# A change to a kernel

A Trainium2 kernel in raw Bass. Each change is traced through the code before it is run; then its result is given, and at the end why.

## The inputs

From the reference program:

~~~python
kernel_name = 'mk_perceiver_d1_seqx_r2_4b3488'
~~~

The reference program's inputs, by name, type and shape:

~~~text
x: float32 [32, 64, 512]
ctx_1024: float32 [32, 1601, 512]
L0_xattn_w_sim: float32 [1536]
L0_xattn_b_sim: float32 [1]
L0_xattn_W_qv: float32 [2048, 512]
L0_xattn_b_qv: float32 [512]
L0_attn_Wq: float32 [512, 512]
L0_attn_bq: float32 [512]
L0_attn_Wk: float32 [512, 512]
L0_attn_bk: float32 [512]
L0_attn_Wv: float32 [512, 512]
L0_attn_bv: float32 [512]
L0_attn_Wm: float32 [512, 512]
L0_attn_bm: float32 [512]
L0_ffn_w_router: float32 [8, 512]
L0_ffn_w1_stack: float32 [8, 512, 512]
L0_ffn_w2_stack: float32 [8, 512, 512]
L0_ffn_ws1: float32 [1024, 512]
L0_ffn_ws2: float32 [512, 1024]
~~~

## The kernel

This version passes the check below. Parts that the changes do not touch are left out, as marked.

~~~python
from contextlib import ExitStack
import concourse.bass as bass
from concourse import mybir
F32 = mybir.dt.float32
I32 = mybir.dt.int32
U32 = mybir.dt.uint32
F32R = mybir.dt.float32r
ALU = mybir.AluOpType
ACT = mybir.ActivationFunctionType
AX = mybir.AxisListType.X
P = 128
B, S, D = 32, 64, 512
J = 1601
T = B * S // P
KD = D // P
# ... lines 16 to 24 left out
FS = 1024
KF = FS // P
E, F = 8, 512
GT = (2 * B * S) // P + E - 1
# ... lines 29 to 34 stand in the diff
EPS = 1e-5
SCALE = float(HD) ** 0.5
MASKED = -1.0e12
BIG = 3.0e38
def perceiver_layer(nc, x, ctx_n, ctx_t, w1, w23, b_sim, w_qv, b_qv, wq, wk, wv, wm, b_qk, bv, bm,
# ... lines 40 to 43 left out
    with ExitStack() as stack:
        def sb(name, shape, dt=F32):
            return stack.enter_context(nc.sbuf_tensor(name, shape, dt))
        def sem(name):
            return stack.enter_context(nc.semaphore(name))
# ... lines 49 to 54 left out
        row_a = sb("row_a", [P, D])
        row_b = sb("row_b", [P, D])
        w23c = sb("w23c", [P, 2, KD])
        bqkc = sb("bqkc", [P, 2, KD])
        bsim = sb("bsim", [P, 1])
# ... lines 60 to 78 left out
        ARENA = 42528
        SPLIT = 21 * KD * P * 2
        with nc.sbuf_tensor("arena", [P, ARENA + T * D], F32) as arena:
            pass
        with nc.sbuf_tensor("raw_weights", [P, 4, KD, D], F32) as raw_weights:
# ... lines 84 to 87 left out
        with nc.sbuf_tensor("raw_ws2", [P, KF, D], F32) as raw_ws2:
            pass
        split_ws2 = sb("split_ws2", [P, 2, KF, D], F32R)
        sb("arena_rest", [P, ARENA + T * D - WS - 2 * KF * D])
        X = arena[:, ARENA:].rearrange("p (t d) -> p t d", d=D)
        used = [0]
        def at(lo):
            used[0] = lo
# ... lines 96 to 114 left out
        w_qv_sb = carve(4 * KD, D)
# ... lines 116 to 118 left out
        hc = carve(D)
        hc2 = carve(D)
# ... lines 121 to 152 left out
        ws2_sb = carve(KF, D)
        ws2_p = split_ws2[:, 1], split_ws2[:, 0]
# ... lines 155 to 157 left out
        raw_ws1 = raw_weights[:, 0:2].rearrange("p a k d -> p (a k d)").rearrange("p (k n) -> p k n", n=FS)
        ws1_lo = as_split(carve(KD, FS))
        at(4 * KD * D + 2 * D)
        ws1_hi = as_split(carve(KD, FS))
        ws1_p = ws1_hi, ws1_lo
        shT_p = [as_split(carve(KF, 2 * P)) for _ in range(2)]
        h2T_p = [as_split(carve(KD, 2 * P)) for _ in range(2)]
        relu = [row_a[:, :], row_b[:, :]]
# ... lines 166 to 194 left out
        inter = row_a[:, :]
        h2_l = row_b[:, :]
        h2T_l = [xgT, interT]
        shT_l = [arena[:, lo:lo + KF * P].rearrange("p (k n) -> p k n", n=P)
                 for lo in (6 * KD * D, 6 * KD * D + 3 * D)]
        assert KF * P == 2 * D
# ... lines 201 to 207 left out
        def group_bank(p, g):
            return bank(5 if isinstance(p, int) and p == 0 and g == 2 else 1 + g)
# ... lines 210 to 216 stand in the diff
        rows_in = sem("rows_in")
        w1_in, w2_in, wr_in = (sem(n) for n in ("w1_in", "w2_in", "wr_in"))
        pool_step, consts_ready = sem("pool_step"), sem("consts_ready")
        pool_go = sem("pool_go")
        dve_step = sem("dve_step")
        stats_ready = sem("stats_ready")
        var_ready, std_ready, ln_ready = sem("var_ready"), sem("std_ready"), sem("ln_ready")
        hc_ready, c_ready, hc2_ready, xb_ready = (
            sem(n) for n in ("hc_ready", "c_ready", "hc2_ready", "xb_ready"))
# ... lines 226 to 253 left out
        ws1_split, ws2_split, wsl_in = sem("ws1_split"), sem("ws2_split"), sem("wsl_in")
        ws1_in, ws2_in = sem("ws1_in"), sem("ws2_in")
# ... lines 256 to 269 left out
        x_v = x.rearrange("(t p) d -> p t d", p=P)
        out_v = out.rearrange("(t p) d -> p t d", p=P)
        block = stack.enter_context(nc.Block())
# ... lines 273 to 283 stand in the diff
                        src = ctx_t[bass.ds(2 * t + h, 1), k].rearrange("o p n -> p (o n)")
                        sp.dma_start(ctxT[h][:, k, :], src).then_inc(ctxT_in[k], 16)
            def load_ctx_N(t, first):
                for q in range(NP):
                    if not first:
                        sp.wait_ge(pv_done, NP * t + (q + 1 - NP))
                    for h in range(2):
                        one = ctx_n[bass.ds(2 * t + h, 1)].rearrange("o j d -> (o j) d")
                        if q < NP - 1:
                            n = JM // (NP - 1)
                            main = one[0:JM * P].rearrange("(p c) d -> p c d", c=JM)
                            sp.dma_start(ctxN[h][:, n * q:n * (q + 1), :],
# ... lines 296 to 307 stand in the diff
                    sp.dma_start(X[:, TX:TY, :], x_v[:, TX:TY, :]).then_inc(x_in[0], 16)
# ... lines 309 to 314 stand in the diff
            sp.wait_ge(sim_done, KD * (T))
            for dst, src in zip(w_raw, (wq, wk, wv, wm)):
                sp.dma_start(dst, src.rearrange("(k p) n -> p k n", p=P)).then_inc(attnw_in, 16)
            sp.wait_ge(c_ready, T)
            sp.dma_start(row_a[:, :], bv.partition_broadcast(P)).then_inc(rows_in, 16)
            sp.wait_ge(xb_ready, T)
            sp.dma_start(row_b[:, :], bm.partition_broadcast(P)).then_inc(rows_in, 16)
            sp.wait_ge(feats_done, T)
            sp.dma_start(raw_ws2[:, :, :], ws2t.rearrange("(k p) n -> p k n", p=P)).then_inc(ws2_in, 16)
# ... lines 324 to 331 left out
            sp.dma_start(raw_ws1, ws1t.rearrange("(k p) n -> p k n", p=P)).then_inc(ws1_in, 16)
# ... lines 333 to 337 left out
            for i in range(2):
                r = slice(TH // 2 * i, TH // 2 * (i + 1))
                sp.wait_ge(x3_ready, TH // 2 * (i + 1))
                sp.dma_start(away[:, r, :], X[:, r, :]).then_inc(x3_out[i], 16)
# ... lines 342 to 371 left out
            for lo, hi, dst, src in ((1, 1 + KD, ws1_sb, ws1t), (1 + KD, 1 + KD + KF, ws2_sb, ws2t)):
                with sp.Fori(lo, hi) as n:
                    for i in range(2):
                        slots(2 * n + i, i)
                    k = bass.ds(n - lo, 1)
                    sp.dma_start(dst[:, k, :], src.rearrange("(k p) n -> p k n", p=P)[:, k, :]).then_inc(wsl_in, 16)
            with sp.Fori(1 + KD + KF, GP - 1) as n:
# ... lines 379 to 383 left out
            sp.dma_start(X[:, 0:TH, :], x3_away.rearrange("(t p) d -> p t d", p=P)).then_inc(x3_back, 16)
            with sp.Fori(0, T - 2) as t:
                sp.wait_ge(mix_ready, t + 1)
                sp.dma_start(out_v[:, bass.ds(t, 1), :], X[:, bass.ds(t, 1), :]).then_inc(out_sem, 16)
            for t in (T - 2, T - 1):
                sp.wait_ge(mix_ready, t + 1)
                sp.wait_ge(x3_ready, t + 1)
                sp.dma_start(out_v[:, t:t + 1, :], X[:, t:t + 1, :]).then_inc(out_sem, 16)
            sp.wait_ge(out_sem, 16 * T)
        @block.gpsimd
        def _(pool):
# ... lines 395 to 407 left out
                                    base=-S, pattern=[[-1, S]], channel_multiplier=1).then_inc(consts_ready, 1)
            def copies(t, first):
# ... lines 410 to 419 stand in the diff
            pool.wait_ge(pv_done, NP * (T))
            for i in range(2):
                nc.gpsimd.memset(Kbd[i], 0.0).then_inc(kbd_zero, 1)
            pool.wait_ge(feats_done, T)
# ... lines 424 to 445 stand in the diff
            nc.gpsimd.iota(iota_k, pattern=[[P, T]], base=0, channel_multiplier=0,
# ... lines 447 to 449 left out
            with pool.Fori(0, T // 2) as n:
                for i in range(2):
# ... lines 452 to 454 left out
                    pool.sem_inc(pool_go, 1)
# ... lines 456 to 461 left out
            def gather(n, i, first):
                if not first:
                    pool.wait_ge(mix_ready, 4 * (n - 1) + i + 1)
                    pool.sem_inc(pool_go, 1)
# ... lines 466 to 468 left out
                pool.sem_inc(pool_go, 1)
# ... lines 470 to 475 left out
            with pool.Fori(1, T // 4) as n:
# ... lines 477 to 479 left out
        def _(act):
            def copy(o, i):
                return nc.scalar.activation(o, i, ACT.Copy)
            def sqrt_of_var(s, lo=0, hi=T):
                act.wait_ge(var_ready, s + 1)
                nc.scalar.activation(var[:, lo:hi], var[:, lo:hi], ACT.Sqrt).then_inc(std_ready, 1)
# ... lines 486 to 492 left out
            def normed_copy(t, i, first=False):
                act.wait_ge(qT_ready, KD * (t + 1))
                if not first:
                    act.wait_ge(feats_done, t - 1)
                copy(F1[i].rearrange("p a b -> p (a b)"), bank(4)).then_inc(F1_ready, 1)
            def after_scores(t, i, first=False, more=True):
                for g in (0, 2):
                    act.wait_ge(et_done, 4 * t + g + 1)
                    if not first and g == 0:
# ... lines 502 to 508 stand in the diff
                for h in range(2):
                    r = slice(S * h, S * (h + 1))
                    nc.scalar.activation(bexp[r, :],
                                         bank(6)[r, S * h:S * (h + 1)], ACT.Exp, bias=nbmax[r, :],
                                         accum_out=bsum[r, :]).then_inc(bexp_ready, 1)
                nc.scalar.activation(ecol, smx, ACT.Exp, bias=nbmax).then_inc(bexp_ready, 1)
                if more:
                    normed_copy(t + 1, 1 - i, first)
            def attended_copy(t):
                act.wait_ge(hqT_done, t + 1)
                copy(F2.rearrange("p a b -> p (a b)"), bank(5)).then_inc(F2_ready, 1)
            def stage_a(t, i, more=True):
                attended_copy(t - 1)
                exp_scores(t, False)
                after_scores(t, i, more=more)
            sqrt_of_var(0, 0, 1)
# ... lines 525 to 533 stand in the diff
            stage_a(T - 2, 0)
            stage_a(T - 1, 1, more=False)
# ... lines 536 to 542 stand in the diff
            def h1_high(t, i, n):
                act.wait_ge(h1T_done, t + 1)
                if n is not None:
# ... lines 546 to 554 left out
            def keys(t, i, n, first):
# ... lines 556 to 558 left out
                for h in range(HG):
                    r = slice(HD * h, HD * (h + 1))
# ... lines 561 to 575 left out
            def stage_b(n, now, last, first=False, second=False, more=True):
                a = 2 * n
                if last:
                    pt_copy(a - 2, second)
                    exp_probs(a - 1, False)
                    attn_high(a - 2, 0, second)
                    pt_copy(a - 1, False)
                if now:
# ... lines 584 to 590 stand in the diff
                    h1_high(a + 2, 0, n + 1)
# ... lines 592 to 596 left out
            for i in range(1, 4):
# ... lines 598 to 604 stand in the diff
            def router(t, i, first, source=None):
# ... lines 606 to 609 left out
            stage_b(T // 2 - 1, True, True, more=False)
# ... lines 611 to 638 left out
            def shared(p, more=True):
                relu_of(p, 0)
                relu_of(p, 1)
                if more:
# ... lines 643 to 650 left out
            with act.Fori(3, TR // 2 - 1) as n:
                for i in range(2):
                    router(2 * n + i, i, False)
            for i in range(2):
# ... lines 655 to 661 stand in the diff
            relu_of(0, 2)
# ... lines 663 to 665 left out
            for t in range(TR, T):
# ... lines 667 to 673 left out
            with act.Fori(1, TA // 2 - 1) as p:
                shared(p)
            shared(TA // 2 - 1, more=False)
# ... lines 677 to 686 left out
            with act.Fori(1, GT) as g:
# ... lines 688 to 708 left out
        def _(dve):
# ... lines 710 to 715 left out
            def finish_norm(s, count, lo=0, hi=T):
                r = slice(lo, hi)
                dve.wait_ge(stats_ready, count)
                step(v.tensor_tensor(mean[:, r], stats[:, r, 1], stats[:, r, 4], ALU.add))
                step(v.tensor_scalar(mean[:, r], mean[:, r], 0.5, None, ALU.mult))
                step(v.tensor_tensor(dmean[:, r], stats[:, r, 1], stats[:, r, 4], ALU.subtract))
                step(v.tensor_tensor(dmean[:, r], dmean[:, r], dmean[:, r], ALU.mult))
                step(v.tensor_tensor(var[:, r], stats[:, r, 2], stats[:, r, 5], ALU.add))
                step(v.scalar_tensor_tensor(var[:, r], dmean[:, r], D / 4.0, var[:, r], ALU.mult, ALU.add))
                v.tensor_scalar(var[:, r], var[:, r], 1.0 / D, EPS, ALU.mult, ALU.add).then_inc(var_ready, 1)
                dve.wait_ge(std_ready, s + 1)
                step(v.reciprocal(rstd[:, r], var[:, r]))
                v.scalar_tensor_tensor(nmr[:, r], mean[:, r], -1.0, rstd[:, r], ALU.mult, ALU.mult
                                       ).then_inc(ln_ready, 1)
                dve.wait_ge(ln_ready, s + 1)
            def x_tile(t):
                return X[:, bass.ds(t, 1), :].rearrange("p o d -> p (o d)")
            def normed(o, t):
# ... lines 734 to 743 stand in the diff
                r = slice(S * h, S * (h + 1))
                step(v.memset(same_batch[r, r], 1.0))
            step(v.tensor_copy(causal[S:P, :], causal_b[S:P, :]))
            def norm_a(t, first):
                if not first:
# ... lines 749 to 754 stand in the diff
            def queries(t, first):
                dve.wait_ge(hcT_done, t + 1)
                if not first:
                    dve.wait_ge(sim_done, KD * (t))
                for k in range(KD):
                    v.tensor_scalar(qT[:, k, :], bank(4)[:, P * k:P * (k + 1)], w23c[:, 1, k:k + 1],
                                    w23c[:, 0, k:k + 1], ALU.mult, ALU.add).then_inc(qT_ready, 1)
            def maxima(t, first):
                dve.wait_ge(sim_done, KD * (t + 1))
                if not first:
                    dve.wait_ge(exp_done, t)
                    dve.wait_ge(bexp_ready, 3 * t)
                    dve.wait_ge(mxb_done, t)
                v.reduce_max(smax, ps[:, 0:4, :].rearrange("p a b -> p (a b)")[:, 0:J], AX).then_inc(max_ready, 1)
                dve.wait_ge(max_ready, t + 1)
                v.tensor_scalar(nsmax, smax, -1.0, None, ALU.mult).then_inc(nmax_ready, 1)
                dve.wait_ge(c_ready, t + 1)
                v.scalar_tensor_tensor(smx, smax, cdot, bsim[:, :], ALU.add, ALU.add).then_inc(smx_ready, 1)
                dve.wait_ge(smx_ready, t + 1)
                v.tensor_scalar(diag, ident[:, :], smx, None, ALU.mult).then_inc(diag_ready, 1)
            def batch_max(t, first):
                dve.wait_ge(mxb_done, t + 1)
                if not first:
                    dve.wait_ge(bexp_ready, 3 * t)
                for h in range(2):
                    r = slice(S * h, S * (h + 1))
                    v.reduce_max(bmax[r, :], bank(6)[r, S * h:S * (h + 1)], AX).then_inc(bmax_ready, 1)
                dve.wait_ge(bmax_ready, 2 * (t + 1))
                v.tensor_scalar(nbmax, bmax, -1.0, None, ALU.mult).then_inc(nbmax_ready, 1)
            def batch_weights(t, first):
                dve.wait_ge(bexp_ready, 3 * (t + 1))
                if not first:
                    dve.wait_ge(hb_done, t)
                v.reciprocal(brec, bsum).then_inc(brec_ready, 1)
                dve.wait_ge(brec_ready, t + 1)
                v.tensor_scalar(bmat, same_batch[:, :], ecol, brec, ALU.mult, ALU.mult).then_inc(bmat_ready, 1)
            def exp_copies(t, first):
                for g in (1, 3):
                    dve.wait_ge(et_done, 4 * t + g + 1)
                    if not first and g == 1:
                        dve.wait_ge(pv_done, NP * (t))
                    if g == 1:
                        v.tensor_copy(ET[:, 4:8, :].rearrange("p a b -> p (a b)"), bank(1)).then_inc(et_dve, 1)
                    else:
                        v.tensor_copy(ET[0:JT, JM, :], bank(3)[0:JT, 0:P]).then_inc(et_dve, 1)
            def attended(t, first):
                dve.wait_ge(exp_done, t + 1)
                v.reciprocal(rs, erow).then_inc(rs_ready, 1)
                dve.wait_ge(pv_done, NP * (t + 1))
                dve.wait_ge(rs_ready, t + 1)
                if not first:
                    dve.wait_ge(hqT_done, t)
                v.tensor_scalar(hq, bank(7), rs, None, ALU.mult).then_inc(hq_ready, 1)
            def features(t, i):
                dve.wait_ge(hb_done, t + 1)
                v.tensor_copy(hbar[:, :, :], bank(6).rearrange("p (k b s) -> p k b s", k=KD, b=2)[:, :, :, 0]
                              ).then_inc(hbar_ready, 1)
                dve.wait_ge(F1_ready, t + 1)
# ... lines 813 to 826 stand in the diff
            def other_chunks(t):
                for k in range(1, KD):
                    combined(t, k)
            def residual_a(t):
                dve.wait_ge(feats_done, t + 1)
                dve.wait_ge(xb_ready, t + 1)
# ... lines 833 to 844 stand in the diff
                    queries(t + 1, False)
                batch_weights(t, False)
                other_chunks(t - 1)
                residual_a(t - 1)
                if more:
# ... lines 850 to 877 stand in the diff
            stage_a(T - 2, 0)
            stage_a(T - 1, 1, more=False)
# ... lines 880 to 883 left out
            def low_part(o, src, high):
                return v.tensor_tensor(o, src.rearrange("p (k n) -> p k n", n=P), high.bitcast(F32), ALU.subtract)
            def h1_low(t, i):
                dve.wait_ge(h1hi_ready, t + 1)
                c = slice(P * i, P * (i + 1))
# ... lines 889 to 895 left out
                                       bqkc[:, row, 2 * j:2 * j + 2].unsqueeze(2).to_broadcast([P, 2, w]), ALU.add)
# ... lines 897 to 903 stand in the diff
            features(T - 1, (T - 1) % 2)
            combined(T - 1, 0)
            low_weights(0)
            other_chunks(T - 1)
            for i in range(2):
# ... lines 909 to 915 stand in the diff
                if not first:
# ... lines 917 to 923 left out
            def values(t, i, first):
# ... lines 925 to 927 left out
                for b in range(2):
                    rb = slice(S * b, S * (b + 1))
                    for e in range(2):
                        src = bank(3)[rb].rearrange("p (g e d) -> p g e d", e=2, d=HD)[:, :, e, :]
                        bias = row_a[rb].rearrange("p (g e d) -> p g e d", e=2, d=HD)[:, :, e, :]
                        v.tensor_tensor(Vbd[i][S * e:S * (e + 1), b, :, HD * e:HD * (e + 1)], src, bias,
                                        ALU.add).then_inc(vbd_ready, 1)
            def masked_scores(t, first):
# ... lines 936 to 944 left out
                v.tensor_tensor(sm, sm, rmax[:, :].unsqueeze(2).to_broadcast([P, H, S]), ALU.subtract
# ... lines 946 to 958 left out
            def residual_b(t):
# ... lines 960 to 963 left out
                row_stats(t).then_inc(stats_ready, 1)
            def stage_b(n, now, last, first=False, second=False, more=True):
# ... lines 966 to 976 left out
                if last:
                    attended_b(a - 2, second)
# ... lines 979 to 985 left out
                if second:
# ... lines 987 to 989 left out
                if more:
# ... lines 991 to 997 stand in the diff
                    attn_low(a - 1, 1)
# ... lines 999 to 1002 left out
                if more:
# ... lines 1004 to 1018 left out
            def norm_c(t, i, first=False):
                if not first:
# ... lines 1021 to 1027 stand in the diff
            stage_b(T // 2 - 1, True, True, more=False)
            masked_scores(T - 1, False)
# ... lines 1030 to 1048 left out
            for i in range(2):
                router(TR - 2 + i, i, False)
            assert TR == 12
# ... lines 1052 to 1056 left out
            def h2_low(p, i):
                dve.wait_ge(h2hi_ready, 2 * p + i + 1)
                c = slice(P * i, P * (i + 1))
# ... lines 1060 to 1063 left out
            def shared_low(p, g):
                dve.wait_ge(shhi_ready, 4 * p + g + 1)
                part = slice(2 * g, 2 * g + 2)
                dve.wait_ge(sq_ready, 4 * p + g + 1)
                v.tensor_tensor(shT_p[1][:, part, :].rearrange("p a b -> p (a b)"), relu[g % 2],
                                shT_p[0][:, part, :].rearrange("p a b -> p (a b)").bitcast(F32), ALU.subtract
                                ).then_inc(shlo_ready, 1)
            def residual_c(t, i):
                dve.wait_ge(shared_done, t + 1)
                v.tensor_tensor(x_tile(t), x_tile(t), bank(5 + i), ALU.add).then_inc(x3_ready, 1)
# ... lines 1074 to 1080 stand in the diff
            for i in range(2):
                norm_c(2 + i, i)
# ... lines 1083 to 1089 left out
            for i in range(2):
                router(TR + 2 + i, i, False)
# ... lines 1092 to 1099 left out
            def shared(p, more=True, norms=True, scatter=None):
                shared_start(p, more, norms)
                if scatter is not None:
                    scattered_norm(scatter)
                shared_rest(p)
                if scatter is not None:
                    scattered_norm(scatter + 1)
            def shared_start(p, more=True, norms=True):
                square(p, 0)
                square(p, 1)
                if more:
                    for i in range(2):
                        h2_low(p + 1, i)
                if norms:
# ... lines 1114 to 1133 left out
            v.tensor_tensor(pr2, lg[:, :, :], over_e(v0), ALU.subtract).then_inc(rexp_in, 1)
# ... lines 1135 to 1138 left out
            for probs, val, arg, onehot in ((pr, v0, e0, oh0), (pr2, v1, e1, oh1)):
                if probs is pr2:
# ... lines 1141 to 1171 left out
            while d < E:
                step(v.tensor_copy(b[:, 0:d], a[:, 0:d]))
                step(v.tensor_tensor(b[:, d:E], a[:, d:E], a[:, 0:E - d], ALU.add))
                a, b, d = b, (st1 if b is st0 else st0), 2 * d
            ends, first_tile = a, b
            step(v.tensor_tensor(first_tile, ends, nt, ALU.subtract))
            step(v.tensor_tensor(slotm, slotm, src, ALU.add))
            step(v.tensor_tensor(slotm, slotm, tot, ALU.subtract))
# ... lines 1180 to 1200 left out
            with dve.Fori(2, 4) as p:
                shared(p, scatter=2 * p - 2)
            shared(4, norms=False, scatter=6)
            shared_start(TA // 2 - 1, more=False, norms=False)
# ... lines 1205 to 1209 left out
            def experts(g, i, now, last, following=None):
                if following is not None:
# ... lines 1212 to 1224 left out
            with dve.Fori(1, GP - 1) as n:
# ... lines 1226 to 1274 left out
        def _(pe):
# ... lines 1276 to 1285 left out
            def normed_T(t, first):
                pe.wait_ge(hc_ready, t + 1)
                if not first:
                    pe.wait_ge(F1_ready, t)
                transposes(bank(4), hc).then_inc(hcT_done, 1)
            def batch_means(t):
                pe.wait_ge(bmat_ready, t + 1)
                pe.wait_ge(hc2_ready, t + 1)
# ... lines 1294 to 1305 stand in the diff
                    pe.wait_ge(et_dve, 2 * t)
                for k in range(KD):
                    pe.wait_ge(ctxT_in[k], 32 * (t + 1))
                    for n, (at_j, w) in enumerate(JB):
                        for h in range(2):
# ... lines 1311 to 1319 stand in the diff
                pe.wait_ge(F3_ready, t + 1)
                for k in range(KD):
                    mm(bank(5), F3[:, k, :], w_qv_sb[:, 2 * KD + k, :], start=False, stop=False)
            def combined_chunk(t, i, k):
                if k == 0:
                    pe.wait_ge(F1_ready, t + 1)
                pe.wait_ge(wc_ready, 2 * (KD * t + k + 1))
                for h in range(2):
                    r = slice(S * h, S * (h + 1))
                    last = mm(bank(5)[r, :], F1[i][:, k, r], Wc[:, h, :], start=False, stop=(k == KD - 1))
                if k < KD - 1:
                    last.then_inc(wc_used, 1)
                else:
                    last.then_inc(feats_done, 1)
            def spread_max(t, first=False):
                pe.wait_ge(diag_ready, t + 1)
                if not first:
                    pe.wait_ge(hbar_ready, t)
                mm(bank(6)[:, 0:P], ones[:, :], diag, start=True, stop=True).then_inc(mxb_done, 1)
            def exp_T(t):
                pe.wait_ge(exp_done, t + 1)
                for c in range(JC):
                    w = P if c < JM else JT
                    last = nc.tensor.transpose(bank(c // 4)[0:w, P * (c % 4):P * (c % 4 + 1)],
# ... lines 1344 to 1350 stand in the diff
                    w = P if c < JM else JT
                    if c == 0:
# ... lines 1353 to 1361 left out
                    for h in range(2):
                        last = mm(bank(7)[S * h:S * (h + 1), :], ET[0:w, c, S * h:S * (h + 1)], ctxN[h][0:w, c, :],
# ... lines 1364 to 1379 stand in the diff
                    normed_T(t + 1, False)
                attend(t, i)
                if more:
                    similarities(t + 1, False)
            normed_T(0, True)
# ... lines 1385 to 1395 stand in the diff
            stage_a(T - 1, 1, more=False)
            attended_T(T - 1, False)
            batch_means(T - 1)
            for i in range(2):
                normed_T_b(i, i)
            features(T - 1)
            for k in range(KD):
                combined_chunk(T - 1, 1, k)
            PASSES = ((0, 0), (0, 1), (1, 0))
            def split_rows(dst, lhs, rhs, arrived=None):
                n = lhs[0].shape[1]
                for k in range(n):
                    if arrived is not None:
                        arrived(k)
                    for i, (a, b) in enumerate(PASSES):
                        last = mm(dst, lhs[a][:, k, :], rhs[b][:, k, :],
                                  start=(k + i == 0), stop=(k == n - 1 and i == 2))
                return last
            def project(dst, w, j, tokens):
                for m in range(2):
                    c = slice(P * (2 * j + m), P * (2 * j + m + 1))
# ... lines 1417 to 1439 left out
            def project_out(t, i):
                pe.wait_ge(ahi_ready, t + 1)
                pe.wait_ge(alo_ready, t + 1)
                split_rows(bank(7), attnT[i], wm_p).then_inc(out_done, 1)
# ... lines 1444 to 1450 left out
            def project_v(i):
                split_rows(bank(3), [p[:, :, P * i:P * (i + 1)] for p in h1T], wv_p).then_inc(v_done, 1)
            def stage_b(n, now, last, first=False, second=False, more=True):
# ... lines 1454 to 1460 left out
                if last:
                    pe.wait_ge(p_ready, a - 1)
                    if not second:
# ... lines 1464 to 1519 left out
            stage_b(1, True, True, second=True)
            with pe.Fori(2, T // 2 - 1) as n:
                stage_b(n, True, True)
            stage_b(T // 2 - 1, True, True, more=False)
# ... lines 1524 to 1582 left out
            for i in range(2):
                router_T(TR - 2 + i, i, False)
                router(TR - 3 + i, 1 - i)
            router(TR - 1, 1)
            def shared_first(p, first=False, second=False):
                pe.wait_ge(h2hi_ready, 2 * (p + 1))
                pe.wait_ge(h2lo_ready, 2 * (p + 1))
                for g in range(KF // 2):
                    if not first:
                        pe.wait_ge(relu_ready, 4 * p + g - 3)
                    if (first or second) and g == 2:
                        pe.wait_ge(lg_read, 3 if second else 2)
                    project(group_bank(p, g), ws1_p, g, h2T_p).then_inc(sh_done, 1)
            def shared_second(p, i, first=False):
# ... lines 1597 to 1601 left out
                split_rows(bank(5 + i), [a[:, :, P * i:P * (i + 1)] for a in shT_p], ws2_p,
                           arrived if i == 0 else None).then_inc(shared_done, 1)
            def shared(p, second=False, more=True):
                shared_first(p)
                for i in range(2):
                    if more:
# ... lines 1608 to 1614 stand in the diff
            for t in range(TR, T):
                if t == TR + 1:
                    pe.wait_ge(relu_ready, 1)
                router_T(t, t % 2, False, late_bank[t % 2])
                if t == TR + 1:
                    pe.wait_ge(relu_ready, 3)
                if t > TR:
                    router(t - 1, 1 - t % 2)
            router(T - 1, 1)
            shared_first(1, second=True)
            pe.wait_ge(msk_ready, 1)
            flat = msk.rearrange("p a b -> p (a b)")
            mm(bank(6)[:, 0:T * E], earlier[:, :], flat, start=True, stop=True)
# ... lines 1628 to 1634 stand in the diff
            shared_second(0, 1, first=True)
            with pe.Fori(2, TA // 2 - 1) as p:
                shared(p)
            shared(TA // 2 - 1, more=False)
            def expert(g):
                return pe.value_load(eg_i[0:1, bass.ds(g, 1)], min_val=0, max_val=E - 1)
            def experts(g, now, last, second=False, between=None):
                if last:
                    pe.wait_ge(inter_ready, g)
                    if not second:
# ... lines 1645 to 1653 left out
                if between is not None:
                    between()
                if last:
                    e = expert(g - 1)
                    if second:
                        pe.wait_ge(w2_in, 96)
                    pe.wait_ge(iT_ready, g)
                    if not second:
# ... lines 1662 to 1673 left out
            experts(1, True, True, second=True)
            with pe.Fori(2, GT - 1) as g:
# ... lines 1676 to 1694 left out
            def first_of_last():
                pe.wait_ge(wsl_in, 16 * (KD + KF))
# ... lines 1697 to 1699 left out
            experts(GT - 1, True, True, between=lambda: last_T(0))
            experts(GT, False, True, between=first_of_last)
# ... lines 1702 to 1712 left out
def kernel(x, ctx_1024, L0_xattn_w_sim, L0_xattn_b_sim, L0_xattn_W_qv, L0_xattn_b_qv, L0_attn_Wq, L0_attn_bq,
# ... lines 1714 to 1726 left out
    ins = {
# ... lines 1728 to 1730 left out
        "w1": w_sim[0:D],
        "w23": np.stack([cols(w_sim[D:2 * D]), cols(w_sim[2 * D:])], axis=1),
# ... lines 1733 to 1752 left out
~~~

## The check

Each version is built for the chip and then run in the instruction-level simulator with its race detector on. The run must end, and the outputs must be finite and agree with the reference within bounds. A version can fail by a data race, a semaphore race, a deadlock, NaN or inf, wrong values, a read of memory that it has not written, or a refusal by the build. The simulator fills memory that was never written with NaN and refuses most reads of bytes that still belong to an earlier tile.

## Change 1, to the kernel above

~~~diff
--- before.py
+++ after.py
@@ -29,6 +29,7 @@
 GP = GT // 2
 TR = T - 4
 TX = 7
+TW = 3
 TY = (TX + T) // 2
 TA = 3 * T // 4
 TH = T // 2
@@ -210,7 +211,7 @@
         def logits(g):
             return bank(3 + 2 * (g % 2))
         x_in = [sem(f"x_in{i}") for i in range(2)]
-        const_in, wqv_in = sem("const_in"), sem("wqv_in")
+        x_early, const_in, wqv_in, wqv_ends_in = (sem(n) for n in ("x_early", "const_in", "wqv_in", "wqv_ends_in"))
         ctxT_in = [sem(f"ctxT_in{k}") for k in range(KD)]
         ctxN_in = [sem(f"ctxN_in{q}") for q in range(NP)]
         attnw_in = sem("attnw_in")
@@ -273,11 +274,9 @@
         @block.sync
         def _(sp):
             sp.dma_start(X[:, 0:1, :], x_v[:, 0:1, :]).then_inc(x_in[0], 16)
-            sp.dma_start(w23c[:, :, :], w23).then_inc(const_in, 16)
-            sp.dma_start(bsim[:, :], b_sim.partition_broadcast(P)).then_inc(const_in, 16)
-            sp.dma_start(row_a[:, :], w1.partition_broadcast(P)).then_inc(const_in, 16)
-            def load_ctx_T(t, first):
-                for k in range(KD):
+            sp.dma_start(w23c[:, :, :], w23).then_inc(x_in[0], 16)
+            def load_ctx_T(t, first, lo=0, hi=KD):
+                for k in range(lo, hi):
                     if not first:
                         sp.wait_ge(sim_done, KD * t + (k + 1 - KD))
                     for h in range(2):
@@ -296,12 +295,18 @@
                                          main[:, n * q:n * (q + 1), :]).then_inc(ctxN_in[q], 16)
                         else:
                             sp.dma_start(ctxN[h][0:JT, JM, :], one[JM * P:J]).then_inc(ctxN_in[q], 16)
-            load_ctx_T(0, True)
-            sp.dma_start(X[:, 1:TX, :], x_v[:, 1:TX, :]).then_inc(rows_in, 16)
+            load_ctx_T(0, True, 0, 1)
+            sp.dma_start(bsim[:, :], b_sim.partition_broadcast(P)).then_inc(const_in, 16)
+            sp.dma_start(row_a[:, :], w1.partition_broadcast(P)).then_inc(const_in, 16)
+            load_ctx_T(0, True, 1, KD)
+            sp.dma_start(X[:, 1:TW, :], x_v[:, 1:TW, :]).then_inc(x_early, 16)
+            load_ctx_N(0, True)
             sp.dma_start(row_b[:, :], b_qv.partition_broadcast(P)).then_inc(rows_in, 16)
             sp.dma_start(bqkc[:, :, :], b_qk).then_inc(rows_in, 16)
-            load_ctx_N(0, True)
-            sp.dma_start(w_qv_sb, w_qv.rearrange("(k p) n -> p k n", p=P)).then_inc(wqv_in, 16)
+            w_qv_v = w_qv.rearrange("(k p) n -> p k n", p=P)
+            sp.dma_start(w_qv_sb[:, KD:3 * KD, :], w_qv_v[:, KD:3 * KD, :]).then_inc(wqv_in, 16)
+            sp.dma_start(w_qv_sb[:, 0:KD, :], w_qv_v[:, 0:KD, :]).then_inc(wqv_ends_in, 16)
+            sp.dma_start(w_qv_sb[:, 3 * KD:4 * KD, :], w_qv_v[:, 3 * KD:4 * KD, :]).then_inc(wqv_ends_in, 16)
             for t in range(1, TX - 1):
                 load_ctx_T(t, False)
                 if t == TX - 3:
@@ -309,6 +314,8 @@
                 if t == TX - 2:
                     sp.dma_start(X[:, TY:T, :], x_v[:, TY:T, :]).then_inc(x_in[1], 16)
                 load_ctx_N(t, False)
+                if t == 1:
+                    sp.dma_start(X[:, TW:TX, :], x_v[:, TW:TX, :]).then_inc(x_early, 16)
             with sp.Fori(TX - 1, T) as t:
                 load_ctx_T(t, False)
                 load_ctx_N(t, False)
@@ -410,10 +417,11 @@
                 pool.wait_ge(hc_ready, t + 1)
                 if not first:
                     pool.wait_ge(hb_done, t)
+                nc.gpsimd.tensor_copy(hc2, hc).then_inc(hc2_ready, 1)
+                if first:
+                    pool.wait_ge(rows_in, 32)
                 xt = X[:, bass.ds(t, 1), :].rearrange("p o d -> p (o d)")
                 nc.gpsimd.tensor_tensor(xt, xt, row_b[:, :], ALU.add).then_inc(xb_ready, 1)
-                nc.gpsimd.tensor_copy(hc2, hc).then_inc(hc2_ready, 1)
-            pool.wait_ge(rows_in, 48)
             copies(0, True)
             with pool.Fori(1, T) as t:
                 copies(t, False)
@@ -424,22 +432,29 @@
             for i in range(2):
                 nc.gpsimd.memset(Vbd[i], 0.0).then_inc(vbd_zero, 1)
             nc.gpsimd.memset(zero, 0.0).then_inc(zero_ready, 1)
-            pool.wait_ge(rows_in, 80)
+            pool.wait_ge(rows_in, 64)
             def add_bm(t):
                 pool.wait_ge(h1_ready, t + 1)
                 xt = X[:, bass.ds(t, 1), :].rearrange("p o d -> p (o d)")
                 nc.gpsimd.tensor_tensor(xt, xt, row_b[:, :], ALU.add).then_inc(xb2_ready, 1)
-            def split_weights(lo, hi, raw, loaded, done):
-                pool.wait_ge(loaded, 16)
-                nc.gpsimd.tensor_copy(hi, raw).then_inc(done, 1)
-                pool.wait_ge(done, 1)
-                nc.gpsimd.tensor_tensor(lo, raw, hi.bitcast(F32), ALU.subtract).then_inc(done, 1)
+            def split_rows(lo, hi, raw, k, done):
+                one = slice(k, k + 1)
+                nc.gpsimd.tensor_copy(hi[:, one, :], raw[:, one, :]).then_inc(done, 1)
+                pool.wait_ge(done, 2 * k + 1)
+                nc.gpsimd.tensor_tensor(lo[:, one, :], raw[:, one, :], hi[:, one, :].bitcast(F32), ALU.subtract
+                                        ).then_inc(done, 1)
             with pool.Fori(0, T // 4) as t:
                 add_bm(t)
-            split_weights(ws2_p[1], ws2_p[0], raw_ws2[:, :, :], ws2_in, ws2_split)
-            with pool.Fori(T // 4, T) as t:
+            pool.wait_ge(ws2_in, 16)
+            for t in range(T // 4, T // 4 + KF):
+                split_rows(ws2_p[1], ws2_p[0], raw_ws2, t - T // 4, ws2_split)
                 add_bm(t)
-            split_weights(ws1_lo, ws1_hi, raw_ws1, ws1_in, ws1_split)
+            with pool.Fori(T // 4 + KF, T) as t:
+                add_bm(t)
+            pool.wait_ge(ws1_in, 16)
+            halves = [w.rearrange("p k (a n) -> p (k a) n", a=2) for w in (ws1_lo, ws1_hi, raw_ws1)]
+            for k in range(2 * KD):
+                split_rows(*halves, k, ws1_split)
             pool.wait_ge(out_done, T)
             nc.gpsimd.iota(iota_m8, pattern=[[1, E]], base=-E, channel_multiplier=0,
                            allow_small_or_imprecise_dtypes=True).then_inc(iota_ready, 1)
@@ -502,7 +517,7 @@
                         act.wait_ge(pv_done, NP * (t))
                     copy(ET[:, 4 * g:4 * g + 4, :].rearrange("p a b -> p (a b)"), bank(g)).then_inc(et_act, 1)
                 if first:
-                    sqrt_of_var(1, 1, TX)
+                    sqrt_of_var(1, 1, TW)
                 act.wait_ge(nbmax_ready, t + 1)
                 if not first:
                     act.wait_ge(bmat_ready, t)
@@ -525,9 +540,11 @@
             normed_copy(0, 0, True)
             exp_scores(0, True)
             after_scores(0, 0, first=True)
-            for t in range(1, TX - 1):
+            stage_a(1, 1)
+            sqrt_of_var(2, TW, TX)
+            for t in range(2, TX - 1):
                 stage_a(t, t % 2)
-            sqrt_of_var(2, TX, T)
+            sqrt_of_var(3, TX, T)
             with act.Fori((TX - 1) // 2, T // 2 - 1) as n:
                 for i in range(2):
                     stage_a(2 * n + i, i)
@@ -536,7 +553,7 @@
             def round_weights(i):
                 act.wait_ge(attnw_in, 64)
                 nc.scalar.activation(w_hi[i], w_raw[i], ACT.Copy).then_inc(w_hi_ready, 1)
-            sqrt_of_var(3, 0, T - 1)
+            sqrt_of_var(4, 0, T - 1)
             attended_copy(T - 1)
             round_weights(0)
             act.wait_ge(pv_done, NP * T)
@@ -584,7 +601,7 @@
                     keys(a, 0, n, first)
                     keys(a + 1, 1, n, first)
                 if now and not more:
-                    sqrt_of_var(5, 0, TR)
+                    sqrt_of_var(6, 0, TR)
                 if last:
                     attn_high(a - 1, 1, second)
                 if more:
@@ -598,7 +615,7 @@
                 round_weights(i)
             act.wait_ge(kbd_zero, 2)
             stage_b(0, True, False, first=True)
-            sqrt_of_var(4, T - 1, T)
+            sqrt_of_var(5, T - 1, T)
             stage_b(1, True, True, second=True)
             with act.Fori(2, T // 2 - 1) as n:
                 stage_b(n, True, True)
@@ -655,7 +672,7 @@
                 h2_high(0, i, True)
             for i in range(2):
                 router(TR - 2 + i, i, False)
-            sqrt_of_var(6, TR, T)
+            sqrt_of_var(7, TR, T)
             relu_of(0, 0, True)
             relu_of(0, 1, True)
             shared_high(0, 0, True)
@@ -734,10 +751,9 @@
                 return v.tensor_scalar(o, x_tile(t), rstd[:, bass.ds(t, 1)], nmr[:, bass.ds(t, 1)], ALU.mult, ALU.add)
             def row_stats(t):
                 return v.bn_stats(stats[:, bass.ds(t, 1), :].rearrange("p o s -> p (o s)"), x_tile(t))
-            dve.wait_ge(x_in[0], 16)
+            dve.wait_ge(x_in[0], 32)
             row_stats(0).then_inc(stats_ready, 1)
             finish_norm(0, 1, 0, 1)
-            dve.wait_ge(const_in, 48)
             dve.wait_ge(consts_ready, 5)
             step(v.memset(same_batch[:, :], 0.0))
             for h in range(2):
@@ -749,6 +765,9 @@
                     dve.wait_ge(hcT_done, t)
                     dve.wait_ge(hc2_ready, t)
                 normed(hc, t).then_inc(hc_ready, 1)
+                if not first:
+                    row_dot(t)
+            def row_dot(t):
                 dve.wait_ge(hc_ready, t + 1)
                 v.scalar_tensor_tensor(Wc[:, 0, :], hc, 1.0, row_a[:, :], ALU.mult, ALU.mult,
                                        accum_out=cdot).then_inc(c_ready, 1)
@@ -813,14 +832,14 @@
                 dve.wait_ge(F2_ready, t + 1)
                 v.tensor_tensor(F3.rearrange("p a b -> p (a b)"), F1[i].rearrange("p a b -> p (a b)"),
                                 F2.rearrange("p a b -> p (a b)"), ALU.mult).then_inc(F3_ready, 1)
-            def combined(t, k, first=False):
+            def combined(t, k, first=False, ahead=2):
                 if k > 0:
                     dve.wait_ge(wc_used, (KD - 1) * t + k)
                 else:
                     dve.wait_ge(hbar_ready, t + 1)
-                    dve.wait_ge(c_ready, min(t + 3, T) if isinstance(t, int) else t + 3)
+                    dve.wait_ge(c_ready, min(t + ahead + 1, T) if isinstance(t, int) else t + ahead + 1)
                 if first:
-                    dve.wait_ge(wqv_in, 16)
+                    dve.wait_ge(wqv_ends_in, 32)
                 for h in range(2):
                     v.scalar_tensor_tensor(Wc[:, h, :], w_qv_sb[:, 3 * KD + k, :], hbar[:, k, h:h + 1],
                                            w_qv_sb[:, k, :], ALU.mult, ALU.add).then_inc(wc_ready, 1)
@@ -833,12 +852,17 @@
                 v.tensor_tensor(x_tile(t), x_tile(t), bank(5), ALU.add).then_inc(x1_ready, 1)
                 dve.wait_ge(x1_ready, t + 1)
                 row_stats(t).then_inc(stats_ready, 1)
-            def stage_a(t, i, second=False, more=True):
+            def early_features(t, i, first=False):
+                features(t, i)
+                combined(t, 0, first, ahead=1)
+                other_chunks(t)
+                residual_a(t)
+            def stage_a(t, i, more=True):
                 maxima(t, False)
                 features(t - 1, 1 - i)
                 if more:
                     norm_a(t + 1, False)
-                combined(t - 1, 0, second)
+                combined(t - 1, 0)
                 batch_max(t, False)
                 exp_copies(t, False)
                 if more:
@@ -850,28 +874,49 @@
                     attended(t, False)
             norm_a(0, True)
             queries(0, True)
+            dve.wait_ge(const_in, 32)
+            row_dot(0)
             maxima(0, True)
-            dve.wait_ge(rows_in, 48)
-            for t in range(1, TX):
+            dve.wait_ge(x_early, 16)
+            for t in range(1, TW):
                 row_stats(t).then_inc(stats_ready, 1)
             batch_max(0, True)
             exp_copies(0, True)
-            finish_norm(1, TX, 1, TX)
+            batch_weights(0, True)
+            finish_norm(1, TW, 1, TW)
             norm_a(1, False)
             queries(1, False)
-            batch_weights(0, True)
             attended(0, True)
-            stage_a(1, 1, second=True)
-            for t in range(2, TX - 2):
+            early_features(0, 0, first=True)
+            maxima(1, False)
+            norm_a(2, False)
+            batch_max(1, False)
+            exp_copies(1, False)
+            queries(2, False)
+            batch_weights(1, False)
+            attended(1, False)
+            early_features(1, 1)
+            dve.wait_ge(x_early, 32)
+            for t in range(TW, TX):
+                row_stats(t).then_inc(stats_ready, 1)
+            maxima(2, False)
+            finish_norm(2, TX + 2, TW, TX)
+            norm_a(3, False)
+            batch_max(2, False)
+            exp_copies(2, False)
+            queries(3, False)
+            batch_weights(2, False)
+            attended(2, False)
+            for t in range(3, TX - 2):
                 stage_a(t, t % 2)
-            dve.wait_ge(x_in[0], 32)
+            dve.wait_ge(x_in[0], 48)
             with dve.Fori(TX, TY) as t:
                 row_stats(t).then_inc(stats_ready, 1)
             stage_a(TX - 2, (TX - 2) % 2)
             dve.wait_ge(x_in[1], 16)
             with dve.Fori(TY, T) as t:
                 row_stats(t).then_inc(stats_ready, 1)
-            finish_norm(2, T + TX - 2, TX, T)
+            finish_norm(3, T + TX - 2, TX, T)
             with dve.Fori((TX - 1) // 2, T // 2 - 1) as n:
                 for i in range(2):
                     stage_a(2 * n + i, i)
@@ -897,7 +942,7 @@
             def low_weights(i):
                 dve.wait_ge(w_hi_ready, i + 1)
                 v.tensor_tensor(w_lo[i], w_raw[i], w_hi[i].bitcast(F32), ALU.subtract).then_inc(w_lo_ready, 1)
-            finish_norm(3, 2 * T - 1, 0, T - 1)
+            finish_norm(4, 2 * T - 1, 0, T - 1)
             for i in range(2):
                 norm_b(i, i, True)
             attended(T - 1, False)
@@ -909,7 +954,7 @@
                 h1_low(i, i)
             low_weights(1)
             residual_a(T - 1)
-            dve.wait_ge(rows_in, 80)
+            dve.wait_ge(rows_in, 64)
             dve.wait_ge(vbd_zero, 2)
             def queries_b(n, j, first):
                 dve.wait_ge(q_done, 2 * n + j + 1)
@@ -991,7 +1036,7 @@
                     norm_b(a + 2, 0)
                     norm_b(a + 3, 1)
                 elif now:
-                    finish_norm(5, 2 * T + TR, 0, TR)
+                    finish_norm(6, 2 * T + TR, 0, TR)
                 if now:
                     values(a, 0, first)
                 if last:
@@ -1021,7 +1066,7 @@
                     dve.wait_ge(h2T_done, t - 1)
                 normed(h2[i], t).then_inc(h2_ready, 1)
             stage_b(0, True, False, first=True)
-            finish_norm(4, 2 * T, T - 1, T)
+            finish_norm(5, 2 * T, T - 1, T)
             stage_b(1, True, True, second=True)
             with dve.Fori(2, T // 2 - 1) as n:
                 stage_b(n, True, True)
@@ -1074,7 +1119,7 @@
             copy_logits(1)
             for i in range(2):
                 h2_low(0, i)
-            finish_norm(6, 3 * T, TR, T)
+            finish_norm(7, 3 * T, TR, T)
             for i in range(2):
                 router(TR + i, i, False)
             copy_logits(2)
@@ -1294,12 +1339,12 @@
                 for k in range(KD):
                     last = mm(bank(6)[:, P * k:P * (k + 1)], hc2[:, P * k:P * (k + 1)], bmat, start=True, stop=True)
                 last.then_inc(hb_done, 1)
-            def attended_T(t, first):
+            def attended_T(t, first=False):
                 pe.wait_ge(hq_ready, t + 1)
                 if not first:
                     pe.wait_ge(x1_ready, t)
                 transposes(bank(5), hq).then_inc(hqT_done, 1)
-            def similarities(t, first):
+            def similarities(t, first, between=None):
                 pe.wait_ge(qT_ready, KD * (t + 1))
                 if not first:
                     pe.wait_ge(et_act, 2 * t)
@@ -1311,9 +1356,11 @@
                             last = mm(bank(n)[S * h:S * (h + 1), 0:w], qT[:, k, S * h:S * (h + 1)],
                                       ctxT[h][:, k, at_j:at_j + w], start=(k == 0), stop=(k == KD - 1))
                     last.then_inc(sim_done, 1)
-            def features(t, second=False):
+                    if between is not None:
+                        between(k)
+            def features(t, first=False):
                 pe.wait_ge(F2_ready, t + 1)
-                if second:
+                if first:
                     pe.wait_ge(wqv_in, 16)
                 for k in range(KD):
                     mm(bank(5), F2[:, k, :], w_qv_sb[:, KD + k, :], start=(k == 0), stop=False)
@@ -1344,7 +1391,7 @@
                                                expS[:, P * c:P * c + w], ident[:, :])
                     if c % 4 == 3 or c == JC - 1:
                         last.then_inc(et_done, 1)
-            def attend(t, i, first=False):
+            def attend(t, i, first=False, alone=False):
                 if not first:
                     pe.wait_ge(hq_ready, t)
                 for c in range(JC):
@@ -1364,16 +1411,21 @@
                                   start=(c == 0), stop=(c == JC - 1))
                     if c % 3 == 2 or c == JC - 1:
                         last.then_inc(pv_done, 1)
-                    if c % 3 == 2 and not first:
+                    if c % 3 == 2 and not alone:
                         combined_chunk(t - 1, 1 - i, c // 3)
             pe.wait_ge(consts_ready, 5)
             def normed_T_b(t, i):
                 pe.wait_ge(h1_ready, t + 1)
                 transposes(bank(i), h1[i]).then_inc(h1T_done, 1)
-            def stage_a(t, i, second=False, more=True):
-                attended_T(t - 1, second)
+            def early_features(t, first=False):
+                attended_T(t, first)
+                batch_means(t)
+                features(t, first)
+                similarities(t + 1, False, between=lambda k: combined_chunk(t, t % 2, k))
+            def stage_a(t, i, more=True):
+                attended_T(t - 1)
                 batch_means(t - 1)
-                features(t - 1, second)
+                features(t - 1)
                 spread_max(t)
                 exp_T(t)
                 if more:
@@ -1385,11 +1437,21 @@
             similarities(0, True)
             spread_max(0, first=True)
             exp_T(0)
-            attend(0, 0, first=True)
+            attend(0, 0, first=True, alone=True)
             normed_T(1, False)
-            similarities(1, False)
-            stage_a(1, 1, second=True)
-            with pe.Fori(1, T // 2 - 1) as n:
+            early_features(0, first=True)
+            spread_max(1)
+            exp_T(1)
+            normed_T(2, False)
+            attend(1, 1, alone=True)
+            early_features(1)
+            spread_max(2)
+            exp_T(2)
+            attend(2, 0, alone=True)
+            normed_T(3, False)
+            similarities(3, False)
+            stage_a(3, 1)
+            with pe.Fori(2, T // 2 - 1) as n:
                 for i in range(2):
                     stage_a(2 * n + i, i)
             stage_a(T - 2, 0)
@@ -1608,7 +1670,7 @@
                         tokens_T_c(p + 1, i)
                 for i in range(2):
                     shared_second(p - 1, i, second)
-            pe.wait_ge(ws1_split, 2)
+            pe.wait_ge(ws1_split, 4 * KD)
             shared_first(0, first=True)
             for i in range(2):
                 tokens_T_c(1, i)
@@ -1628,7 +1690,7 @@
             mm(bank(6)[:, T * E:2 * T * E], ones[:, :], flat, start=True, stop=True).then_inc(prefix_done, 1)
             for i in range(2):
                 tokens_T_c(2, i)
-            pe.wait_ge(ws2_split, 2)
+            pe.wait_ge(ws2_split, 2 * KF)
             pe.wait_ge(lg_read, T // KD)
             shared_second(0, 0, first=True)
             pe.wait_ge(prefix_read, 2)
~~~

### Trace

1. Hunks in order.
- TW=3 is added.
- Semaphores x_early and wqv_ends_in are added.
- SP prologue: w23c moves onto x_in[0]; const_in covers bsim and row_a; X[1:3] goes on x_early; row_b and bqkc on rows_in; w_qv_sb is split over wqv_in and wqv_ends_in.
- SP loop: X[3:7] is loaded at t=1 on x_early.
- Pool copies: hc2 is written before the X add, and the rows_in wait becomes 32.
- Pool weight splitting goes row by row (ws2_split, ws1_split); rows_in 80 becomes 64.
- Act: sqrt_of_var(1) covers 1..TW, a new norm index 2 covers TW..TX, later indices shift by one.
- DVE: x_in[0] wait 32; row_dot leaves norm_a; combined takes `ahead`; early_features is added; the prologue is reordered, with batch_weights(0) moved; counts are renumbered.
- PE: attended_T, similarities, features, attend, early_features; prologue of tiles 0 to 2; ws1_split and ws2_split waits.

2. Does x_in[0] still mean what its waits need? X[:,0:1] and w23c give 32, and DVE waits 32 before row_stats(0) and before queries(0) reads w23c. The third increment, X[7:11], is issued at t=4 behind sim_done waits that need queries(0), so it cannot help meet the 32. DVE then waits 48 before row_stats(7). The Trainium skill warns that two DMAs sharing a semaphore can satisfy an intermediate count; here 32 is the full sum of what can be in flight. Closed.

3. x_early: X[1:3] gives 16 and X[3:7] gives 32. The second is issued after load_ctx_N(1), whose last wait is pv_done NP. That count needs attend(0), whose ET chunks 4..7 come from exp_copies(0), placed on DVE after `dve.wait_ge(x_early, 16)`. The PE lines that wait for et_dve inside attend are left out. No fault is shown.

4. const_in 32 covers bsim and row_a; DVE waits it before row_dot(0) and before maxima(0), which reads bsim. rows_in 32 covers row_b and bqkc, and the pool waits for it before the first add. The bv load needs c_ready 16, and norm_a(2) already needs hc2_ready 2, which the pool gives only after its rows_in wait. The later 64 is 32 plus bv and bm. Closed.

5. w_qv: PE features(0) reads KD..3KD-1 after wqv_in 16. DVE combined(0,0,first) reads 0..KD-1 and 3KD..4KD-1 after wqv_ends_in 32. The ranges match the three DMAs.

6. Pool splitting: split_rows at k waits done ≥ 2k+1 after its own copy, which is the 2k+1st increment. The totals are 2*KF=16 for ws2 and 2*(2*KD)=16 for ws1, against waits `2 * KF` and `4 * KD`, both 16. KF=8 rows starting at tile T//4=4 end at 12, and the Fori covers 12..15. Counts agree.

7. Wc scratch: row_dot writes Wc[:,0,:]. row_dot(2) follows residual_a(0), which waits feats_done 1; row_dot(3) follows feats_done 2. combined(0,0,ahead=1) waits c_ready 2, given by norm_a(1); combined(1,0) waits 3, given by norm_a(2); combined(2,0) in stage_a(3) waits 5, given by norm_a(4). No wait there lies ahead of its producer in the DVE order.

8. Norm counts: finish_norm(1,TW) needs stats_ready 3: tiles 0, 1 and 2. finish_norm(2, TX+2=9): 7 tile statistics plus residual_a(0) and residual_a(1) make 9. finish_norm(3, T+TX-2=21): 16 tiles plus residuals 0..4 make 21, as stage_a(5) does residual 4. Consistent.

9. Now the DVE prologue order against Act for tile 0. DVE issues, in order: `batch_max(0, True)`, `exp_copies(0, True)`, `batch_weights(0, True)`, `finish_norm(1, TW, 1, TW)`. Before the change finish_norm(1) and norm_a(1), queries(1) stood ahead of batch_weights(0). Question: can bexp_ready reach the count that batch_weights(0) needs before finish_norm(1) runs?

10. batch_weights(0) begins with `dve.wait_ge(bexp_ready, 3 * (t + 1))`, that is 3. The only printed increments of bexp_ready are in Act's after_scores: two in the h loop and one for ecol, exactly 3 per tile.

11. Act's after_scores(0, 0, first=True) runs the copies for g=0 and g=2, then `if first: sqrt_of_var(1, 1, TW)`, then `act.wait_ge(nbmax_ready, t + 1)`, then the three Exp instructions. So all three bexp_ready increments stand behind sqrt_of_var(1).

12. sqrt_of_var(1) does `act.wait_ge(var_ready, s + 1)`, that is var_ready ≥ 2. finish_norm gives one increment per call: finish_norm(0) makes 1, and the second comes from finish_norm(1). On DVE that call stands after batch_weights(0).

13. The cycle: DVE at bexp_ready ≥ 3 (value 0) waits for Act; Act at var_ready ≥ 2 (value 1) waits for DVE. The Trainium skill describes ScalarE and VectorE queues as strict FIFO, and raw instruction streams are not reordered, so neither can pass its wait. Could an omitted line break it? exp_scores(0) is not printed, but 3 per tile is exactly accounted for by the printed increments, matching maxima's `3 * t`. Before the change the same Act order worked because finish_norm(1) preceded batch_weights(0) on DVE. The cycle stands.

14. Remaining places: PE early_features(0) interleaves combined_chunk into bank 5 between similarities(1) into banks 0..3, after et_act 2 and et_dve 2. DVE's early_features(0) feeds F3 and Wc in the order PE consumes them. No cycle appears there, but PE batch_means(0) needs bmat_ready, which is behind the stuck wait.

15. Weighing: the shared semaphores, Wc reuse and split counts close on the printed lines. The stall of steps 9 to 13 is met in tile 0 on every schedule. The run is expected to stop with DVE in batch_weights(0) and Act in sqrt_of_var(1), before any output is written.

Verdict before the run: it deadlocks (chance of passing: 3 in 100).

### Result

The version deadlocked.

~~~text
DeadlockException: Deadlock detected!
simulate(): machine quiescent with 25 timeline(s) still parked — deadlock:
  core 0 I-1070: parked on SemWait { wait: SyncWait { sync_type: semaphore, id: 125, ant_name: Some("var_ready"), wait_mode: sem_ge_imm, wait_value: Some(2), wait_reg: None }, receive_overhead_ns: 8 }
  core 0 I-109: parked on SemWait { wait: SyncWait { sync_type: semaphore, id: 135, ant_name: Some("sim_done"), wait_mode: sem_ge_imm, wait_value: Some(5), wait_reg: None }, receive_overhead_ns: 0 }
  core 0 I-1776: parked on SemWait { wait: SyncWait { sync_type: semaphore, id: 156, ant_name: Some("bexp_ready"), wait_mode: sem_ge_imm, wait_value: Some(3), wait_reg: None }, receive_overhead_ns: 7 }
[cut]
~~~

## Trying a fix

Steps 9 to 13 found this: I-1070 is Act's var_ready 2, I-1776 DVE's bexp_ready 3. The same slip recurs: Act's sqrt_of_var(2) waits for var_ready 3 ahead of attended_copy(1), while early_features(1), ahead of finish_norm(2), needs F2_ready 2. Both orders need mending.

~~~diff
--- before.py
+++ after.py
@@ -542,6 +542,9 @@
             after_scores(0, 0, first=True)
             stage_a(1, 1)
+            attended_copy(1)
+            exp_scores(2, False)
             sqrt_of_var(2, TW, TX)
-            for t in range(2, TX - 1):
+            after_scores(2, 0)
+            for t in range(3, TX - 1):
                 stage_a(t, t % 2)
             sqrt_of_var(3, TX, T)
@@ -883,6 +886,6 @@
             batch_max(0, True)
             exp_copies(0, True)
+            finish_norm(1, TW, 1, TW)
             batch_weights(0, True)
-            finish_norm(1, TW, 1, TW)
             norm_a(1, False)
             queries(1, False)
~~~

finish_norm(1) now supplies var_ready 2 before DVE waits for bexp_ready 3. Act supplies F2_ready 2 before it waits for var_ready 3, and sqrt_of_var(2) still precedes the normed_copy(3) that needs queries(3). All totals stay as they were. exp_scores(2) likely needs maxima(2) and finished transposes, both ahead of finish_norm(2). The remaining risk is a race or a count on left-out lines that the deadlock hid. Chance of passing: 77 in 100.

The patched version passed the check.

The run confirms that both cycles are gone in the simulator; the patched version was not run on a chip. Neither hunk was tested alone, so the second cycle rests on the printed order of the code; no run stopped on it. The patch cures the fault but takes back one move of the change, `batch_weights(0, True)` ahead of `finish_norm(1, ...)`, and tile 2's Act copies in `after_scores(2, 0)` still stand behind the wait for `var_ready` 3, as they did in the change. Placing `sqrt_of_var(1, 1, TW)` after Act's three `bexp_ready` increments, but before the `normed_copy(1, ...)` that needs `queries(1)`, could keep that move. The forecast about `exp_scores(2)` guessed at left-out lines.

## Why change 1 failed

The deciding rule is the code's wait order together with the strict FIFO that the Trainium skill gives for ScalarE and VectorE: an increment behind a blocked wait in its own stream cannot help a stream that waits for it. Before the change, `finish_norm(1)` stood ahead of `batch_weights(0)`, and there was neither an `early_features(1)` on DVE nor a `sqrt_of_var(2, ...)` between tiles 1 and 2 on Act. The second cycle falls under the same rule. A chip would hang too.

The trace in hindsight. The forecast was right, by the real cause. Steps 9 to 13 decide it.

Step 5 is false in "combined(0,0,first) reads 0..KD-1 and 3KD..4KD-1": with k=0 it reads rows 0 and 3KD=12 only; the later chunks read the rest.

Step 14 tests only `early_features(0)` and so misses the tile-1 cycle on `F2_ready` 2 and `var_ready` 3, which the patched version does not have.

Step 3 rested on left-out PE lines. The parked `sim_done` 5 fits SP at t=2, k=0 (4*2+1-4), so `load_ctx_N(1)` and the second `x_early` load had been issued. Step 13 counted `bexp_ready` from printed lines although `exp_scores` is not printed; the stall agrees.

To carry over. When a change reorders one engine's prologue, list each cross-engine wait it moves or adds and check that the other engine's increments do not stand behind a wait for something now issued later; repeat this for every peeled tile, not only the first.
